# Shorter tail after the last attention pair: FFN hidden tiles in the idle exp-score banks, an earlier LN2 transpose, a later output step, and a new order at k = 10

A Trainium2 kernel in raw Bass, reviewed for correctness before it was run.

## The reference

~~~python
import numpy as np
import jax
import jax.numpy as jnp
def _softmax(x, axis=-1):
    return jax.nn.softmax(x, axis=axis)
def _gelu(x):
    return jax.nn.gelu(x, approximate=True)
def _silu(x):
    return jax.nn.silu(x)
def _sigmoid(x):
    return jax.nn.sigmoid(x)
def _layernorm(x, axis=-1, eps=1e-05):
    m = jnp.mean(x, axis=axis, keepdims=True)
    v = jnp.var(x, axis=axis, keepdims=True)
    return (x - m) / jnp.sqrt(v + eps)
def _scatter_add(tgt, idx, src, axis=0):
    return tgt.at[idx].add(src)
def _segment_sum(src, seg, n):
    return jax.ops.segment_sum(src, seg, n)
kernel_name = 'mk_xattn_ffn_d1_seqx_r8_799e19'
def setup_inputs(seed: int=0):
    np.random.seed(seed)
    _w = jnp.asarray
    def _rec_inputs():
        import jax
        import jax.numpy as jnp
        _rk = jax.random.key(seed)
        x = -0.0002928 + 1 * jax.random.normal(jax.random.fold_in(_rk, 1), (32, 64, 256), jnp.float32)
        _lenS = 64 - jax.random.randint(jax.random.fold_in(_rk, 7), (32,), 0, max(1, 64 // 4) + 1, jnp.int32)
        _lenS2 = 64 - jax.random.randint(jax.random.fold_in(_rk, 8), (32,), 0, max(1, 64 // 4) + 1, jnp.int32)
        _ctx_2048P = jax.random.normal(jax.random.fold_in(_rk, 11), (32, 16, 256), jnp.float32)
        _ctx_2048c = jax.random.dirichlet(jax.random.fold_in(_rk, 511), 0.3 * jnp.ones((16,), jnp.float32), (32, 64))
        _ctx_2048t = jnp.einsum('bsk,bkd->bsd', _ctx_2048c, _ctx_2048P)
        _ctx_2048t = _ctx_2048t * jax.lax.rsqrt(jnp.mean(jnp.square(_ctx_2048t)) + 1e-12) * 0.953939
        ctx_2048 = -1.39393e-06 + 0.999914 * (_ctx_2048t + 0.3 * jax.random.normal(jax.random.fold_in(_rk, 611), (32, 64, 256), jnp.float32))
        return (x, ctx_2048)
    x, ctx_2048 = _rec_inputs()
    def _L0_xattn_setup():
        import math
        import jax, jax.numpy as jnp
        import numpy as np
        N_HEADS = 8
        CHANNELS = 64
        K_CH = CHANNELS // N_HEADS
        THETA = 10000.0
        def _rope_freqs(length, dim):
            inv_freq = 1.0 / THETA ** (jnp.arange(0, dim, 2, dtype=jnp.float32) / dim)
            f = jnp.arange(length, dtype=jnp.float32)[:, None] * inv_freq[None, :]
            return jnp.concatenate([f, f], axis=-1)
        def _apply_rotary(pos, t):
            half = t.shape[-1] // 2
            rot = jnp.concatenate([-t[..., half:], t[..., :half]], axis=-1)
            return t * jnp.cos(pos) + rot * jnp.sin(pos)
        def _proj(inp, W, b):
            return jnp.einsum('oc,bct->bot', W, inp) + b[None, :, None]
        key = jax.random.key(seed)
        ks = jax.random.split(key, 10)
        B, C, T = (4, CHANNELS, 256)
        bound = math.sqrt(6.0 / (C + C))
        def w(k):
            return jax.random.uniform(k, (C, C), jnp.float32, -bound, bound)
        return {'x': jax.random.normal(ks[0], (B, C, T), jnp.float32), 'c': jax.random.normal(ks[1], (B, C, T), jnp.float32), 'Wq': w(ks[2]), 'bq': jnp.zeros((C,), jnp.float32), 'Wk': w(ks[3]), 'bk': jnp.zeros((C,), jnp.float32), 'Wv': w(ks[4]), 'bv': jnp.zeros((C,), jnp.float32), 'Wo': w(ks[5]), 'bo': jnp.zeros((C,), jnp.float32)}
    _L0_xattn_all = _L0_xattn_setup()
    _L0_xattn_in = {k: v for k, v in _L0_xattn_all.items() if k in ('Wq', 'bq', 'Wk', 'bk', 'Wv', 'bv', 'Wo', 'bo')}
    del _L0_xattn_all
    def _L0_ffn_setup():
        import jax, jax.numpy as jnp
        import numpy as np
        B, S, D, H = (8, 512, 256, 640)
        def ternarize_weight(w):
            abs_mean = jnp.maximum(jnp.mean(jnp.abs(w)), 1e-05)
            thr = 0.7 * abs_mean
            one = jnp.ones((), dtype=w.dtype)
            q = jnp.where(w > thr, one, jnp.where(w < -thr, -one, jnp.zeros((), dtype=w.dtype)))
            return w + jax.lax.stop_gradient(q * abs_mean - w)
        key = jax.random.key(seed)
        k1, k2, k3 = jax.random.split(key, 3)
        x = jax.random.normal(k1, (B, S, D), dtype=jnp.float32)
        w_fc = jax.random.normal(k2, (H, D), dtype=jnp.float32) / np.sqrt(D).astype(np.float32)
        w_proj = jax.random.normal(k3, (D, H), dtype=jnp.float32) / np.sqrt(H).astype(np.float32)
        return {'x': x, 'w_fc': w_fc, 'w_proj': w_proj}
    _L0_ffn_all = _L0_ffn_setup()
    _L0_ffn_in = {k: v for k, v in _L0_ffn_all.items() if k in ('w_fc', 'w_proj')}
    del _L0_ffn_all
    return {'x': x, 'ctx_2048': ctx_2048, 'L0_xattn_Wq': _L0_xattn_in['Wq'], 'L0_xattn_bq': _L0_xattn_in['bq'], 'L0_xattn_Wk': _L0_xattn_in['Wk'], 'L0_xattn_bk': _L0_xattn_in['bk'], 'L0_xattn_Wv': _L0_xattn_in['Wv'], 'L0_xattn_bv': _L0_xattn_in['bv'], 'L0_xattn_Wo': _L0_xattn_in['Wo'], 'L0_xattn_bo': _L0_xattn_in['bo'], 'L0_ffn_w_fc': _L0_ffn_in['w_fc'], 'L0_ffn_w_proj': _L0_ffn_in['w_proj']}
def reference(x, ctx_2048, L0_xattn_Wq, L0_xattn_bq, L0_xattn_Wk, L0_xattn_bk, L0_xattn_Wv, L0_xattn_bv, L0_xattn_Wo, L0_xattn_bo, L0_ffn_w_fc, L0_ffn_w_proj):
    import jax
    import jax.numpy as jnp
    def _L0_xattn_ref(x, c, Wq, bq, Wk, bk, Wv, bv, Wo, bo):
        import math
        import jax, jax.numpy as jnp
        import numpy as np
        N_HEADS = 8
        CHANNELS = 64
        K_CH = CHANNELS // N_HEADS
        THETA = 10000.0
        def _rope_freqs(length, dim):
            inv_freq = 1.0 / THETA ** (jnp.arange(0, dim, 2, dtype=jnp.float32) / dim)
            f = jnp.arange(length, dtype=jnp.float32)[:, None] * inv_freq[None, :]
            return jnp.concatenate([f, f], axis=-1)
        def _apply_rotary(pos, t):
            half = t.shape[-1] // 2
            rot = jnp.concatenate([-t[..., half:], t[..., :half]], axis=-1)
            return t * jnp.cos(pos) + rot * jnp.sin(pos)
        def _proj(inp, W, b):
            return jnp.einsum('oc,bct->bot', W, inp) + b[None, :, None]
        b, _, t_t = x.shape
        t_s = c.shape[2]
        q_emb = _rope_freqs(t_t, K_CH)
        k_emb = _rope_freqs(t_s, K_CH)
        def split_heads(t):
            return t.reshape(b, N_HEADS, K_CH, t.shape[2]).transpose(0, 1, 3, 2)
        q = split_heads(_proj(x, Wq, bq))
        k = split_heads(_proj(c, Wk, bk))
        v = split_heads(_proj(c, Wv, bv))
        q = _apply_rotary(q_emb, q)
        k = _apply_rotary(k_emb, k)
        scores = jnp.einsum('bhtc,bhsc->bhts', q, k) / math.sqrt(K_CH)
        p_attn = jax.nn.softmax(scores, axis=-1)
        out = jnp.einsum('bhts,bhsc->bhtc', p_attn, v)
        out = out.transpose(0, 1, 3, 2).reshape(b, N_HEADS * K_CH, t_t)
        return _proj(out, Wo, bo)
    def _L0_ffn_ref(x, w_fc, w_proj):
        import jax, jax.numpy as jnp
        import numpy as np
        B, S, D, H = (8, 512, 256, 640)
        def ternarize_weight(w):
            abs_mean = jnp.maximum(jnp.mean(jnp.abs(w)), 1e-05)
            thr = 0.7 * abs_mean
            one = jnp.ones((), dtype=w.dtype)
            q = jnp.where(w > thr, one, jnp.where(w < -thr, -one, jnp.zeros((), dtype=w.dtype)))
            return w + jax.lax.stop_gradient(q * abs_mean - w)
        h = jnp.einsum('bsd,hd->bsh', x, ternarize_weight(w_fc))
        h = jnp.square(jax.nn.relu(h))
        return jnp.einsum('bsh,dh->bsd', h, ternarize_weight(w_proj))
    x = x + _L0_xattn_ref(_layernorm(x, axis=-1), ctx_2048, L0_xattn_Wq, L0_xattn_bq, L0_xattn_Wk, L0_xattn_bk, L0_xattn_Wv, L0_xattn_bv, L0_xattn_Wo, L0_xattn_bo)
    x = x + _L0_ffn_ref(_layernorm(x, axis=-1), L0_ffn_w_fc, L0_ffn_w_proj)
    return x
_drawn_inputs = setup_inputs
def setup_inputs(seed=0):
    import zlib
    import numpy as np
    out = dict(_drawn_inputs(seed))
    spreads = {'L0_xattn_bq': (0.0, 0.286),
     'L0_xattn_bk': (0.0, 0.8),
     'L0_xattn_bv': (0.0, 0.1),
     'L0_xattn_bo': (0.0, 0.1)}
    factors = {}
    for name, (base, spread) in spreads.items():
        noise = np.random.default_rng([zlib.crc32(name.encode()), seed]).standard_normal(out[name].shape)
        drawn = base * np.exp(spread * noise) if base else spread * noise
        out[name] = jnp.asarray(drawn.astype(out[name].dtype))
    for name, factor in factors.items():
        out[name] = (out[name] * factor).astype(out[name].dtype)
    return out
~~~

## The kernel before

This version passed the check below.

Parts that the change does not touch are left out, as marked.

~~~python
from contextlib import ExitStack
import concourse.bass as bass
from concourse import mybir
F32 = mybir.dt.float32
BF16 = mybir.dt.bfloat16
F16 = mybir.dt.float16
ALU = mybir.AluOpType
ACT = mybir.ActivationFunctionType
AX_X = mybir.AxisListType.X
BATCHES, C, T = 32, 64, 256
HEADS = 8
KC = C // HEADS
HID = 640
PAIRS = BATCHES // 2
P = 128
G = 2 * HEADS
TT = T // P
HT = HID // P
PARTS = 3
ROWS = PARTS * PARTS * KC
MROWS = ROWS + PARTS
RING = 3
WARM = 3
FILL = 2
EPS = 1e-5
RELU_SCALE = 1.0 / 16.0
SCALE = float(KC) ** -0.5
ORDER = [0, 2, 4, 6, 1, 3, 5, 7]
SMALL = [
# ... lines 30 to 32 left out
FIRST_FULL, LOOP_STEPS = 6, 9
STEPS = PAIRS + 6
class Count:
    def __init__(self, j, c):
        self.j, self.c = j, c
    def back(self, d):
        return Count(self.j, self.c - d)
    @property
    def real(self):
        return not isinstance(self.j, int) or 0 <= self.c < PAIRS
    @property
    def slot(self):
        return self.c % RING
    def times(self, k, more):
        fixed = self.c * k + more
        return fixed if isinstance(self.j, int) else self.j * (RING * k) + fixed
    def turns(self, k, more=0):
        fixed = (self.c // RING + 1) * k + more
        return fixed if isinstance(self.j, int) else self.j * k + fixed
def is_first(n):
    return isinstance(n.j, int) and n.c == 0
def is_last(n):
    return isinstance(n.j, int) and n.c == PAIRS - 1
def user_before(user, s):
    users = next(users for users in SMALL if user in dict(users))
    at = [u for u, _ in users].index(user)
    line = [(u, s.back(lag)) for u, lag in users[:at]]
    for d in range(1, STEPS):
        line = [(u, s.back(d + lag)) for u, lag in users] + line
    return next(((u, n) for u, n in reversed(line) if n.real), None)
def run_steps(engine, step):
    for c in range(FIRST_FULL):
        step(Count(0, c))
    with engine.Fori(0, LOOP_STEPS // RING, 1) as j:
        for u in range(RING):
            step(Count(j, FIRST_FULL + u))
    for c in range(FIRST_FULL + LOOP_STEPS, STEPS):
        step(Count(0, c))
def xattn_ffn(nc, x, ctx_in, wq_bd, wk_bd, wv_bd, wo_bd, bq_col, bk_col, bv_col, bo_col, wfc_t, wproj_t,
              cos_t, sin_t, ident_t, out):
    with ExitStack() as ctx:
        def sb(name, shape, dt):
            return ctx.enter_context(nc.sbuf_tensor(name, shape, dt))
        def psum(name, shape, dt):
            return ctx.enter_context(nc.psum_tensor(name, shape, dt))
        def sem(name):
            return ctx.enter_context(nc.semaphore(name))
        spread = nc.dram_tensor("spread", [RING, 2, PARTS, P, T], BF16, kind="Internal").ap()
# ... lines 81 to 135 left out
        x2lo = sb("x2lo", [P, TT, P], F16)
        hid = sb("hid", [P, HT * P], F32)
        hid_sq = sb("hid_sq", [P, HT * P], F32)
        hid_hi = sb("hid_hi", [P, HT * P], F16)
        hid_lo = sb("hid_lo", [P, HT * P], F16)
        xout = sb("xout", [P, RING, T], F32)
        max_ps = psum("max_ps", [P, 2, TT, T], F32)
        exp_ps = psum("exp_ps", [P, RING, TT, T], F32)
        att_ps = psum("att_ps", [P, 2 * T], F32)
        small_ps = psum("small_ps", [P, 2, 2 * T], F32)
        def small(user):
            which = [user in dict(users) for users in SMALL].index(True)
            return small_ps[:, which, 0:T]
        s_early = sem("project_consts_loaded")
        s_const = sem("const_loaded")
# ... lines 151 to 186 left out
        s_mt = sem("max_turned")
        s_mk = sem("max_rows_kept")
        s_es = sem("exp_scores_made")
        s_ex = sem("probs_made")
        s_pv = sem("attended_made")
        s_raw = sem("raw_kept")
        s_at = sem("raw_turned")
        s_nm = sem("normalise_step")
        s_bk = sem("attended_turned")
        s_ak = sem("attended_kept")
        s_wo = sem("wo_made")
        s_xt = sem("x2_turned")
        s_xh = sem("x2_high")
        s_xl = sem("x2_low")
        s_hd = sem("hidden_made")
        s_hr = sem("hidden_kept")
        s_hh = sem("hidden_high")
        s_h2 = sem("hidden_squared")
        s_hl = sem("hidden_low")
        s_f2 = sem("ffn2_made")
        s_fin = sem("xout_made")
        taken = {"max0": (s_mk, 2, 1), "max1": (s_mk, 2, 2), "xT": (s_xl, 1, 1), "v": (s_vk, 2, 2),
                 "att0": (s_nm, 6, 3), "att1": (s_nm, 6, 6), "back": (s_ak, 1, 1), "wo": (s_ln2, 5, 1),
                 "k": (s_kq, 2, 1), "q": (s_kq, 2, 2), "hid0": (s_hr, 3, 1), "hid1": (s_hr, 3, 2),
                 "hid2": (s_hr, 3, 3), "ffn2": (s_fin, 1, 1)}
        block = ctx.enter_context(nc.Block())
        def times_cos(engine, n):
            engine.wait_ge(s_early, 16 * 6)
            engine.wait_ge(s_kq, n.times(2, 2))
            engine.tensor_tensor(qk_rot[:, n.slot, :, :], qk[:, n.slot, :, :],
                                 cos[:].unsqueeze(1).broadcast_to([P, 2, T]), ALU.mult).then_inc(s_rot, 1)
        def plus_swapped_times_sin(engine, n):
            engine.wait_ge(s_swap[n.slot], n.turns(32))
            engine.tensor_tensor(rot_sin[:], qk_swap[:, n.slot, :, :],
                                 sin[:].unsqueeze(1).broadcast_to([P, 2, T]), ALU.mult).then_inc(s_rot, 1)
            engine.wait_ge(s_rot, n.times(3, 2))
            engine.tensor_tensor(qk_rot[:, n.slot, :, :], qk_rot[:, n.slot, :, :], rot_sin[:], ALU.add)\
                .then_inc(s_rot, 1)
        def rest_of(engine, n):
            engine.wait_ge(s_hi, n.times(1, 1))
            engine.tensor_tensor(rest[:], qk_rot[:, n.slot, :, :], parts[:, n.slot, :, 0, :], ALU.subtract)\
                .then_inc(s_rest, 1)
        def low_part_of(engine, n):
# ... lines 230 to 234 left out
        def _(sp):
            def rows(dram, n):
                first = n.times(P, 0)
                if isinstance(first, int):
                    return dram[first:first + P, :]
                return dram[bass.ds(sp.snap(first), P), :]
            def load_x(n):
                if n.real:
                    x_rows = rows(x, n)
                    if not isinstance(n.j, int) or n.c >= RING:
                        sp.wait_ge(s_ln1, n.back(RING).times(4, 4))
                    sp.dma_start(xin[:, n.slot, :], x_rows).then_inc(s_xin[n.slot], 16)
            def load_ctx(n):
                if n.real:
                    ctx_rows = rows(ctx_in, n)
                    if not isinstance(n.j, int) or n.c >= RING:
                        sp.wait_ge(s_v, n.back(RING).times(1, 1))
                    sp.dma_start(cin[:, n.slot, :], ctx_rows).then_inc(s_cin[n.slot], 16)
# ... lines 253 to 255 left out
            load_ctx(Count(0, 0))
            for dst, src in ((wq[:], wq_bd), (bq[:], bq_col), (wk[:], wk_bd), (bk[:], bk_col),
                             (cos[:], cos_t), (sin[:], sin_t)):
                sp.dma_start(dst, src).then_inc(s_early, 16)
            load_x(Count(0, 1))
            load_ctx(Count(0, 1))
            sp.dma_start(wfc[:], wfc_t).then_inc(s_wload, 16)
            sp.dma_start(wproj[:], wproj_t).then_inc(s_wload, 16)
            def load_late():
                sp.wait_ge(s_fill, 2)
                sp.dma_start(k_rows[ROWS:MROWS, :, :, :].rearrange("p u g t -> p (u g) t"),
                             ones16[0:PARTS, :].unsqueeze(1).broadcast_to([PARTS, RING * G, T])).then_inc(s_rowones, 16)
                for dst, src in ((wv[:], wv_bd), (ident[:], ident_t), (wo[:], wo_bd), (bv[:], bv_col),
                                 (bo[:], bo_col)):
                    sp.dma_start(dst, src).then_inc(s_const, 16)
            def store_maxima(n, b):
                if not n.real:
                    return
                u = n.slot
                sp.wait_ge(s_mk, n.times(2, 1 + b))
# ... lines 276 to 329 left out
            for u in range(RING):
                sp.wait_ge(s_out[u], 16 + 16 * len(range(u, PAIRS, RING)))
        @block.gpsimd
        def _(pool):
# ... lines 334 to 346 left out
            def step(s):
# ... lines 348 to 360 left out
                if n.real and not is_last(n):
                    pool.wait_ge(s_hr, n.times(3, 3))
                    pool.tensor_tensor(hid_sq[:], hid[:], hid[:], ALU.mult).then_inc(s_h2, 1)
                    pool.wait_ge(s_h2, n.times(1, 1))
                    pool.wait_ge(s_hh, n.times(1, 1))
# ... lines 366 to 373 left out
        def _(act):
# ... lines 375 to 377 left out
            def keep_kq(n, which, made, user):
                if n.real:
                    src = small(user)
                    act.wait_ge(made, n.times(1, 1))
                    if which == 1 and (not isinstance(n.j, int) or n.c >= RING):
                        act.wait_ge(s_rot, n.back(RING).times(3, 3))
                    act.activation(qk[:, n.slot, which, :], src, ACT.Identity,
                                   bias=(bk if which else bq)[:, 0:1]).then_inc(s_kq, 1)
            def keep_v(n):
                if n.real:
                    if isinstance(n.j, int) and n.c == 0:
                        act.wait_ge(s_const, 16 * 5)
                        act.activation(ident16[:], ident[:], ACT.Copy).then_inc(s_id16, 1)
                    src = small("v")
                    act.wait_ge(s_v, n.times(1, 1))
                    if not isinstance(n.j, int) or n.c >= RING:
                        act.wait_ge(s_pv, n.back(RING).times(8, 8))
                    else:
                        act.wait_ge(s_columns, 3 + 3 * n.slot)
                    dst = values[:, n.slot, :, :, :].rearrange("p t g c -> p (t g c)")
                    for o in range(2):
                        act.activation(
                            dst.rearrange("p (m o c) -> p m o c", o=2, c=32)[:, :, o, 8 * o:8 * o + 8],
                            src.rearrange("p (m o c) -> p m o c", o=2, c=8)[:, :, o, :], ACT.Copy)\
                            .then_inc(s_vk, 1)
            def keep_max(n, b):
                if n.real:
                    src = small(f"max{b}")
                    act.wait_ge(s_mt, n.times(2, 1 + b))
                    if not isinstance(n.j, int) or n.c >= 1:
                        act.wait_ge(s_mrow[b][n.back(1).slot], n.back(1).turns(16))
                    turned = src[:, 0:P].bitcast(BF16)
                    act.activation(max_rows[:, b, :], turned[0:PARTS * HEADS, :], ACT.Copy).then_inc(s_mk, 1)
            def keep_raw(n, b):
                if n.real:
                    act.wait_ge(s_pv, n.times(8, 4 * b + 4))
                    if not isinstance(n.j, int) or n.c >= 1:
                        act.wait_ge(s_at, n.times(2, b - 1))
                    act.activation(raw[:, b, :], att_ps[:, 0:T], ACT.Copy).then_inc(s_raw, 1)
            def keep_attended(n):
                if n.real:
                    src = small("back")
                    act.wait_ge(s_bk, n.times(1, 1))
                    if not isinstance(n.j, int) or n.c >= 1:
                        act.wait_ge(s_wo, n.times(1, 0))
                    act.activation(attended[:], src, ACT.Copy).then_inc(s_ak, 1)
            def exp(n, k):
                if n.real:
                    act.wait_ge(s_es, n.times(G, k + 1))
                    if not isinstance(n.j, int) or n.c >= 1:
                        act.wait_ge(s_pv, n.times(8, -8 + 2 * (k // 4) + 2))
                    act.activation(probs[:, k, :, :], exp_ps[:, (n.slot + k) % RING, :, :], ACT.Exp, scale=SCALE)\
                        .then_inc(s_ex, 1)
            def high(n):
                if n.real:
                    act.wait_ge(s_rot, n.times(3, 3))
                    if not isinstance(n.j, int) or n.c >= RING:
                        act.wait_ge(s_wrote[n.slot], n.turns(16, -16))
                    act.activation(parts[:, n.slot, :, 0, :], qk_rot[:, n.slot, :, :], ACT.Copy).then_inc(s_hi, 1)
            def middle(n):
                if n.real:
                    act.wait_ge(s_rest, n.times(1, 1))
                    act.activation(parts[:, n.slot, :, 1, :], rest[:], ACT.Copy).then_inc(s_mid, 1)
            def relu(n, i):
                if n.real:
                    src = small(f"hid{i}")
                    act.wait_ge(s_hd, n.times(3, i + 1))
                    if i == 0 and (not isinstance(n.j, int) or n.c >= 1):
                        act.wait_ge(s_h2, n.times(1, 0))
                        act.wait_ge(s_hh, n.times(1, 0))
                    cols = T if i < 2 else P
                    act.activation(hid[:, i * T:i * T + cols], src[:, 0:cols], ACT.Relu,
                                   scale=RELU_SCALE).then_inc(s_hr, 1)
            def square(n):
                if n.real:
                    act.wait_ge(s_hr, n.times(3, 3))
                    if not isinstance(n.j, int) or n.c >= 1:
                        act.wait_ge(s_f2, n.times(1, 0))
                        act.wait_ge(s_hl, n.times(1, 0))
                    act.activation(hid_hi[:], hid[:], ACT.Square).then_inc(s_hh, 1)
            def x2_high(n):
                if n.real:
                    src = small("xT")
                    act.wait_ge(s_xt, n.times(1, 1))
                    if not isinstance(n.j, int) or n.c >= 1:
                        act.wait_ge(s_hd, n.times(3, 0))
                    act.activation(x2hi[:].rearrange("p a b -> p (a b)"), src, ACT.Copy).then_inc(s_xh, 1)
            def step(s):
                maxima_of, attending, ending = s.back(2), s.back(3), s.back(4)
                high(s.back(1))
                for k in range(G):
                    exp(attending, k)
                    if k == 1:
                        middle(s.back(1))
                        keep_v(maxima_of)
                    if k == 2:
                        keep_kq(s, 1, s_k, "k")
                    if k == 3:
                        keep_max(attending, 1)
                    if k == 4:
                        keep_raw(ending, 1)
                        keep_kq(s, 0, s_q, "q")
                    if k == 5:
                        x2_high(s.back(5))
                    if k == 7:
                        relu(s.back(5), 0)
                    if k == 9:
                        relu(s.back(5), 1)
                    if k == 10:
                        relu(s.back(5), 2)
                        keep_attended(ending)
                        square(s.back(5))
                    if k == 11:
                        keep_raw(attending, 0)
                    if k == 12:
                        keep_max(maxima_of, 0)
            run_steps(act, step)
        @block.vector
        def _(dve):
            def stats_of(src, at, done):
                dve.bn_stats(stats[:, at, :], src).then_inc(done, 1)
            def moments_of(n, at, done, k, first):
                dve.wait_ge(done, n.times(k, first + 1))
                dve.sem_inc(s_stats, 1)
                dve.bn_aggr(moments[:, at, :], stats[:, at, :]).then_inc(done, 1)
            def var_eps_of(n, at, done, k, first):
                dve.wait_ge(done, n.times(k, first + 2))
                dve.tensor_scalar(var_eps[:, at:at + 1], moments[:, at, 1:2], EPS, None, ALU.add)\
                    .then_inc(done, 1)
            def normalised(n, src, at, dst, done, made):
                dve.wait_ge(made, n.times(1, 1))
                dve.tensor_scalar(dst, src, moments[:, at, 0:1], rstd[:, at:at + 1], ALU.subtract, ALU.mult)\
                    .then_inc(done, 1)
            def ln1(n, i):
                if n.real:
# ... lines 513 to 519 left out
                    if i == 3:
                        if not isinstance(n.j, int) or n.c >= RING:
                            dve.wait_ge(s_q, n.back(RING).times(1, 1))
                        normalised(n, xin[:, n.slot, :], 0, xnorm[:, n.slot, :], s_ln1, s_pow1)
            def ln2(n, i):
                if n.real:
                    u = n.slot
                    if i == 0:
                        src = small("wo")
                        dve.wait_ge(s_wo, n.times(1, 1))
                        dve.wait_ge(s_xres[u], n.turns(16))
                        dve.scalar_tensor_tensor(out=x2[:, u, :], in0=src, scalar=out_bias[:, 0:1],
                                                 in1=xres[:, u, :], op0=ALU.add, op1=ALU.add).then_inc(s_ln2, 1)
                    if i == 1:
# ... lines 534 to 539 left out
                    if i == 4:
                        if not isinstance(n.j, int) or n.c >= 1:
                            dve.wait_ge(s_xt, n.times(1, 0))
                        normalised(n, x2[:, u, :], 1, x2norm[:], s_ln2, s_pow2)
            def x2_low(n):
                if n.real:
                    src = small("xT")
                    dve.wait_ge(s_xh, n.times(1, 1))
                    if not isinstance(n.j, int) or n.c >= 1:
                        dve.wait_ge(s_hd, n.times(3, 0))
                    dve.tensor_tensor(x2lo[:].rearrange("p a b -> p (a b)"), src,
                                      x2hi[:].rearrange("p a b -> p (a b)"), ALU.subtract).then_inc(s_xl, 1)
            def head_max(n, k):
# ... lines 553 to 580 left out
            def divide(n, b):
                if n.real:
                    src = small(f"att{b}")
                    heads = src.rearrange("p (m o c) -> p m o c", o=4, c=KC)
                    dve.wait_ge(s_nm, n.times(6, 3 * b + 1))
                    if not isinstance(n.j, int) or n.c >= 1:
                        dve.wait_ge(s_bk, n.times(1, 0))
                    half_heads = HEADS // 2
                    for t in range(TT):
                        at = slice(t * half_heads, (t + 1) * half_heads)
                        dve.tensor_tensor(
# ... lines 592 to 594 left out
                            .broadcast_to([P, half_heads, 2, KC]), ALU.mult).then_inc(s_nm, 1)
            def finish(n):
                if n.real:
                    u = n.slot
                    src = small("ffn2")
                    dve.wait_ge(s_f2, n.times(1, 1))
                    dve.wait_ge(s_out[u], n.turns(16))
                    dve.scalar_tensor_tensor(out=xout[:, u, :], in0=src, scalar=fscale[:, 1:2], in1=x2[:, u, :],
                                             op0=ALU.mult, op1=ALU.add).then_inc(s_fin, 1)
            def hidden_low(n):
                dve.wait_ge(s_hr, n.times(3, 3))
                dve.tensor_tensor(hid_sq[:], hid[:], hid[:], ALU.mult).then_inc(s_h2, 1)
                dve.wait_ge(s_h2, n.times(1, 1))
                dve.wait_ge(s_hh, n.times(1, 1))
# ... lines 609 to 629 left out
            def make_ternary(i):
                w, w3 = ((wfc, fc3), (wproj, proj3))[i]
                flat, flat3 = (t[:].rearrange("p a b -> p (a b)") for t in (w, w3))
                dve.wait_ge(s_prep, 6 + 2 * i)
                dve.tensor_scalar(below[:], flat, wnthr[:, i:i + 1], None, ALU.is_lt).then_inc(s_prep, 1)
                dve.wait_ge(s_prep, 7 + 2 * i)
                dve.scalar_tensor_tensor(out=flat3, in0=flat, scalar=wthr[:, i:i + 1], in1=below[:],
                                         op0=ALU.is_gt, op1=ALU.subtract).then_inc(s_prep, 1)
            def step(s):
                maxima_of, attending, ending = s.back(2), s.back(3), s.back(4)
                if isinstance(s.j, int) and s.c == 1:
                    rest_of(dve, s.back(1))
                    low_part_of(dve, s.back(1))
                    prepare_sums()
                split_max(attending, 1, 0)
                split_max(attending, 1, 1)
                split_max(attending, 1, 2)
                for k in range(G):
                    head_max(maxima_of, k)
                    if k == 0:
                        split_max(attending, 1, 3)
                        finish(s.back(6))
                    if k == 1:
                        ln2(s.back(5), 4)
                    if k == 5:
                        x2_low(s.back(5))
                    if k in (1, 2, 3):
                        ln1(s.back(-1), k - 1)
                    if k == 7:
                        if is_last(s.back(5)):
                            hidden_low(s.back(5))
                        invert(ending, 1)
                    if k == 8:
                        divide(ending, 1)
                        split_max(maxima_of, 0, 0)
                    if k == 9:
                        split_max(maxima_of, 0, 1)
                    if k == 10:
                        split_max(maxima_of, 0, 2)
                    if k == 11:
                        split_max(maxima_of, 0, 3)
                    if k in (12, 13, 14, 15):
                        ln2(ending, k - 12)
                    if k == 9:
                        ln1(s.back(-1), 3)
                        if isinstance(s.j, int) and s.c == 1:
                            prepare_means()
                            for i in range(2):
                                make_ternary(i)
                    if k == 14:
                        invert(attending, 0)
                divide(attending, 0)
                if is_first(s):
                    times_cos(dve, s)
# ... lines 684 to 688 left out
        def _(pe):
            def claim(user, s):
                before = user_before(user, s)
                if before:
                    user_left, n = before
                    done, for_a_pair, at = taken[user_left]
                    pe.wait_ge(done, n.times(for_a_pair, at))
                return small(user)
            def make_k(s):
                if s.real:
                    dst = claim("k", s)
                    pe.wait_ge(s_cin[s.slot], s.turns(16))
                    pe.matmul(dst, wk[:], cin[:, s.slot, :], start=True, stop=True).then_inc(s_k, 1)
            def make_v(n, s):
                if n.real:
                    dst = claim("v", s)
                    for t in range(TT):
                        mm = pe.matmul(dst[:, t * P:(t + 1) * P], cin[:, n.slot, t * P:(t + 1) * P], wv[:],
                                       start=True, stop=True)
                    mm.then_inc(s_v, 1)
            def make_q(s):
                if s.real:
                    dst = claim("q", s)
                    pe.wait_ge(s_ln1, s.times(4, 4))
                    pe.matmul(dst, wq[:], xnorm[:, s.slot, :], start=True, stop=True).then_inc(s_q, 1)
            def turn_max(n, b, s):
                if n.real:
                    turned = claim(f"max{b}", s)[:, 0:P].bitcast(BF16)
                    if isinstance(n.j, int) and n.c == 0:
                        pe.wait_ge(s_id16, 1)
                    pe.wait_ge(s_mc, n.times(8, 4 * b + 4))
# ... lines 720 to 723 left out
            def max_scores(n, k):
                if n.real:
                    u, g = n.slot, k // HEADS * HEADS + ORDER[k % HEADS]
                    if k == 0:
                        pe.wait_ge(s_rows[u], n.turns(64))
                    if k >= 2 or not isinstance(n.j, int) or n.c >= 1:
                        pe.wait_ge(s_mx, n.times(G, k - 1))
                    for t in range(TT):
# ... lines 732 to 734 left out
            def exp_scores(n, k):
                if n.real:
                    u, g = n.slot, k // HEADS * HEADS + ORDER[k % HEADS]
                    if k % HEADS == 0:
                        pe.wait_ge(s_mrow[k // HEADS][u], n.turns(16))
                    if k >= RING or not isinstance(n.j, int) or n.c >= 1:
                        pe.wait_ge(s_ex, n.times(G, k + 1 - RING))
                    for t in range(TT):
                        mm = pe.matmul(exp_ps[:, (u + k) % RING, t, :], k_rows[0:MROWS, u, g, t * P:(t + 1) * P],
                                       q_rows[0:MROWS, u, g, :], start=True, stop=True)
                    mm.then_inc(s_es, 1)
            def attend(n, part):
                if n.real:
                    quad, t = part // 2, part % 2
                    b, odd = quad // 2, quad % 2
                    if t == 0:
                        pe.wait_ge(s_ex, n.times(G, 4 * quad + 4))
                    if part == 0:
                        pe.wait_ge(s_vk, n.times(2, 2))
                        if isinstance(n.j, int) and n.c == 0:
                            pe.wait_ge(s_prep, 2)
                    if part == 4 or part == 0 and (not isinstance(n.j, int) or n.c >= 1):
                        pe.wait_ge(s_raw, n.times(2, b))
                    for j in range(4):
# ... lines 759 to 762 left out
                    mm.then_inc(s_pv, 1)
            def turn(dst, parts_in, done):
                for t in range(TT):
                    mm = pe.transpose(dst[:, t * P:(t + 1) * P], parts_in[t], ident[:])
                mm.then_inc(done, 1)
            def turn_raw(n, b, s):
                if n.real:
                    dst = claim(f"att{b}", s)
                    pe.wait_ge(s_raw, n.times(2, b + 1))
                    turn(dst, [raw[:, b, t * P:(t + 1) * P] for t in range(TT)], s_at)
            def turn_back(n, s):
                if n.real:
                    dst = claim("back", s)
                    pe.wait_ge(s_nm, n.times(6, 6))
                    turn(dst, [by_target[:, t, :, :].rearrange("p b c -> p (b c)") for t in range(TT)], s_bk)
            def project_out(n, s):
                if n.real:
                    dst = claim("wo", s)
                    pe.wait_ge(s_ak, n.times(1, 1))
                    pe.matmul(dst, wo[:], attended[:], start=True, stop=True).then_inc(s_wo, 1)
            def turn_x2(n, s):
                if n.real:
                    dst = claim("xT", s)
                    pe.wait_ge(s_ln2, n.times(5, 5))
                    turn(dst, [x2norm[:, t * P:(t + 1) * P] for t in range(TT)], s_xt)
            def hidden(n, i, s):
                if n.real:
                    dst = claim(f"hid{i}", s)
                    if i == 0:
                        pe.wait_ge(s_xl, n.times(1, 1))
                        if isinstance(n.j, int) and n.c == 0:
                            pe.wait_ge(s_prep, 10)
                    for h in range(2 * i, min(2 * i + 2, HT)):
                        at = (h - 2 * i) * P
                        for m, (t, half) in enumerate((t, half) for half in (x2hi, x2lo) for t in range(TT)):
                            mm = pe.matmul(dst[:, at:at + P], fc3[:, t, h * P:(h + 1) * P],
                                           half[:, t, :], start=(m == 0), stop=(m == 3))
                    mm.then_inc(s_hd, 1)
            def ffn2(n, s):
                if n.real:
                    dst = claim("ffn2", s)
                    pe.wait_ge(s_hh, n.times(1, 1))
                    for m, (h, half) in enumerate((h, half) for half in (hid_hi, hid_lo) for h in range(HT)):
                        if m == HT:
                            pe.wait_ge(s_hl, n.times(1, 1))
                        mm = pe.matmul(dst, half[:, h * P:(h + 1) * P], proj3[:, h, :],
                                       start=(m == 0), stop=(m == 2 * HT - 1))
                    mm.then_inc(s_f2, 1)
            pe.wait_ge(s_early, 16 * 6)
            def totals():
                pe.wait_ge(s_const, 16 * 5)
                pe.wait_ge(s_ones, 1)
                pe.wait_ge(s_wred, 2)
                pe.matmul(att_ps[:, 0:2], ones[:], wsum[:], start=True, stop=True)
                pe.matmul(att_ps[:, 4:5], wo[:], bv[:], start=True, stop=True).then_inc(s_wtot, 1)
            def keep_clock():
                for i in range(WARM):
                    pe.matmul(exp_ps[:, 0, :, :].rearrange("p a b -> p (a b)"), ones[:],
                              wfc[:, 0, 0:2 * T], start=True, stop=True)
            def step(s):
                maxima_of, attending, ending, feeding = s.back(2), s.back(3), s.back(4), s.back(5)
                for k in range(G):
                    if k in (0, 2, 4):
                        attend(ending, 5 + k // 2)
                    if k in (7, 8, 10, 11, 14):
                        attend(attending, (7, 8, 10, 11, 14).index(k))
                    exp_scores(attending, k)
                    max_scores(maxima_of, k)
                    if k == 1:
                        make_v(maxima_of, s)
                    if k == 2:
                        make_k(s)
                    if k == 3:
                        turn_max(attending, 1, s)
                    if k == 4:
                        make_q(s)
                        if isinstance(s.j, int) and s.c == 1:
                            totals()
                            keep_clock()
                    if isinstance(s.j, int) and s.c == 2:
                        for i in range(FILL):
                            for t in range(TT):
                                pe.matmul(exp_ps[:, i % RING, t, :], q_rows[0:ROWS, 0, 0, 0:P], k_rows[0:ROWS, 0, 0, :],
                                      start=True, stop=True)
                    if k == 5:
                        turn_x2(feeding, s)
                    if k == 7:
                        hidden(feeding, 0, s)
                        turn_raw(ending, 1, s)
                    if k == 9:
                        hidden(feeding, 1, s)
                    if k == 10:
                        hidden(feeding, 2, s)
                        turn_back(ending, s)
                    if k == 12:
                        project_out(ending, s)
                        turn_max(maxima_of, 0, s)
                    if k == 14:
                        turn_raw(attending, 0, s)
                    if k == 15:
                        ffn2(feeding, s)
            run_steps(pe, step)
def kernel(x, ctx_2048, L0_xattn_Wq, L0_xattn_bq, L0_xattn_Wk, L0_xattn_bk, L0_xattn_Wv, L0_xattn_bv,
           L0_xattn_Wo, L0_xattn_bo, L0_ffn_w_fc, L0_ffn_w_proj):
    import numpy as np
    import concourse.bacc as bacc
    from concourse.bass_utils import run_bass_kernel_spmd
    def by_channel(w):
        t = np.zeros((2, C, KC, 2, HEADS), np.float32)
        for b in range(2):
            t[b, :, :, b, :] = np.asarray(w).reshape(HEADS, KC, C).transpose(2, 1, 0)
        return t.reshape(P, P)
    def bias_by_channel(v):
        t = np.zeros((KC, 2, HEADS), np.float32)
        for b in range(2):
            t[:, b, :] = np.asarray(v).reshape(HEADS, KC).transpose(1, 0)
        return t.reshape(P, 1)
    wv_bd = np.zeros((2, C, 2, C), np.float32)
    wo_bd = np.zeros((2, C, 2, C), np.float32)
# ... lines 882 to 889 left out
    angle = (np.arange(T, dtype=np.float32)[None, :] * np.tile(inv, 2)[:, None]).astype(np.float32)
# ... lines 891 to 905 left out
    args = [nc.dram_tensor(f"in_{name}", a.shape, F32, kind="ExternalInput").ap() for name, a in arrays.items()]
    out = nc.dram_tensor("out_x", (BATCHES * C, T), F32, kind="ExternalOutput").ap()
    xattn_ffn(nc, *args, out)
    r = run_bass_kernel_spmd(nc, [{f"in_{name}": a for name, a in arrays.items()}], core_ids=[0])
    return r.results[0]["out_x"].reshape(BATCHES, C, T)
~~~

## The change

Once the last pair's heads are finished, the three `exp_ps` banks stand idle. The hidden tiles of the last two pairs move there, so their matmuls no longer queue behind each other and behind the FFN output in a single small bank. In those tail steps the x2 transpose and its high half move from k = 5 to k = 1, and `finish` of the pair before moves behind `x2_low`, which shortens the critical chain. In every step `turn_back` and `keep_attended` now go ahead of hidden tile 2, so the attention output reaches the output projection sooner.

~~~diff
--- before.py
+++ after.py
@@ -50,8 +50,10 @@
         fixed = (self.c // RING + 1) * k + more
         return fixed if isinstance(self.j, int) else self.j * k + fixed
 def is_first(n):
     return isinstance(n.j, int) and n.c == 0
+def no_heads_after(n):
+    return isinstance(n.j, int) and n.c >= PAIRS - 2
 def is_last(n):
     return isinstance(n.j, int) and n.c == PAIRS - 1
 def user_before(user, s):
     users = next(users for users in SMALL if user in dict(users))
@@ -204,8 +206,10 @@
         s_h2 = sem("hidden_squared")
         s_hl = sem("hidden_low")
         s_f2 = sem("ffn2_made")
         s_fin = sem("xout_made")
+        def hidden_bank(n, i):
+            return exp_ps[:, i, 0, :] if no_heads_after(n) else small(f"hid{i}")
         taken = {"max0": (s_mk, 2, 1), "max1": (s_mk, 2, 2), "xT": (s_xl, 1, 1), "v": (s_vk, 2, 2),
                  "att0": (s_nm, 6, 3), "att1": (s_nm, 6, 6), "back": (s_ak, 1, 1), "wo": (s_ln2, 5, 1),
                  "k": (s_kq, 2, 1), "q": (s_kq, 2, 2), "hid0": (s_hr, 3, 1), "hid1": (s_hr, 3, 2),
                  "hid2": (s_hr, 3, 3), "ffn2": (s_fin, 1, 1)}
@@ -439,9 +443,9 @@
                     act.wait_ge(s_rest, n.times(1, 1))
                     act.activation(parts[:, n.slot, :, 1, :], rest[:], ACT.Copy).then_inc(s_mid, 1)
             def relu(n, i):
                 if n.real:
-                    src = small(f"hid{i}")
+                    src = hidden_bank(n, i)
                     act.wait_ge(s_hd, n.times(3, i + 1))
                     if i == 0 and (not isinstance(n.j, int) or n.c >= 1):
                         act.wait_ge(s_h2, n.times(1, 0))
                         act.wait_ge(s_hh, n.times(1, 0))
@@ -464,10 +468,13 @@
                     act.activation(x2hi[:].rearrange("p a b -> p (a b)"), src, ACT.Copy).then_inc(s_xh, 1)
             def step(s):
                 maxima_of, attending, ending = s.back(2), s.back(3), s.back(4)
                 high(s.back(1))
+                turn_at = 5 if s.back(3).real else 1
                 for k in range(G):
                     exp(attending, k)
+                    if k == turn_at:
+                        x2_high(s.back(5))
                     if k == 1:
                         middle(s.back(1))
                         keep_v(maxima_of)
                     if k == 2:
@@ -476,17 +483,15 @@
                         keep_max(attending, 1)
                     if k == 4:
                         keep_raw(ending, 1)
                         keep_kq(s, 0, s_q, "q")
-                    if k == 5:
-                        x2_high(s.back(5))
                     if k == 7:
                         relu(s.back(5), 0)
                     if k == 9:
                         relu(s.back(5), 1)
                     if k == 10:
+                        keep_attended(ending)
                         relu(s.back(5), 2)
-                        keep_attended(ending)
                         square(s.back(5))
                     if k == 11:
                         keep_raw(attending, 0)
                     if k == 12:
@@ -647,13 +652,16 @@
                 for k in range(G):
                     head_max(maxima_of, k)
                     if k == 0:
                         split_max(attending, 1, 3)
-                        finish(s.back(6))
+                        if attending.real:
+                            finish(s.back(6))
                     if k == 1:
                         ln2(s.back(5), 4)
                     if k == 5:
                         x2_low(s.back(5))
+                        if not attending.real:
+                            finish(s.back(6))
                     if k in (1, 2, 3):
                         ln1(s.back(-1), k - 1)
                     if k == 7:
                         if is_last(s.back(5)):
@@ -786,9 +794,13 @@
                     pe.wait_ge(s_ln2, n.times(5, 5))
                     turn(dst, [x2norm[:, t * P:(t + 1) * P] for t in range(TT)], s_xt)
             def hidden(n, i, s):
                 if n.real:
-                    dst = claim(f"hid{i}", s)
+                    if no_heads_after(n):
+                        pe.wait_ge(s_ex, G * PAIRS)
+                    else:
+                        claim(f"hid{i}", s)
+                    dst = hidden_bank(n, i)
                     if i == 0:
                         pe.wait_ge(s_xl, n.times(1, 1))
                         if isinstance(n.j, int) and n.c == 0:
                             pe.wait_ge(s_prep, 10)
@@ -820,8 +832,9 @@
                     pe.matmul(exp_ps[:, 0, :, :].rearrange("p a b -> p (a b)"), ones[:],
                               wfc[:, 0, 0:2 * T], start=True, stop=True)
             def step(s):
                 maxima_of, attending, ending, feeding = s.back(2), s.back(3), s.back(4), s.back(5)
+                turn_at = 5 if s.back(3).real else 1
                 for k in range(G):
                     if k in (0, 2, 4):
                         attend(ending, 5 + k // 2)
                     if k in (7, 8, 10, 11, 14):
@@ -843,18 +856,18 @@
                         for i in range(FILL):
                             for t in range(TT):
                                 pe.matmul(exp_ps[:, i % RING, t, :], q_rows[0:ROWS, 0, 0, 0:P], k_rows[0:ROWS, 0, 0, :],
                                       start=True, stop=True)
-                    if k == 5:
+                    if k == turn_at:
                         turn_x2(feeding, s)
                     if k == 7:
                         hidden(feeding, 0, s)
                         turn_raw(ending, 1, s)
                     if k == 9:
                         hidden(feeding, 1, s)
                     if k == 10:
+                        turn_back(ending, s)
                         hidden(feeding, 2, s)
-                        turn_back(ending, s)
                     if k == 12:
                         project_out(ending, s)
                         turn_max(maxima_of, 0, s)
                     if k == 14:
~~~

## The check

The check is the build for the chip, then a run in the instruction-level simulator with its race detector on. The run must end, and the outputs must be finite and agree with the reference within bounds. The ways it can end:

A. it passes
B. a data race: two accesses to the same memory (SBUF, PSUM or DRAM) that nothing orders, a PSUM bank conflict among them
C. a semaphore race: a wait that different increments can meet, or an increment or clear that is not ordered with a wait and can change what the wait sees
D. deadlock or hang: instructions wait on each other for ever, whether the build finds the cycle, the simulator stops, or the run times out
E. NaN or inf turns up in an output or on the way
F. wrong values: finite, but they differ from the reference by more than the check allows
G. a read of memory that was never written or still holds another tile's data, or an access out of bounds
H. the build refuses the kernel: no space, an operand or instruction that the hardware rules do not allow, or a check of the builder such as low-precision accumulation
I. the chip stops the program with an error

## The review, before the run

**Where the new branches apply.** `STEPS` is 22. Steps 0-5 and 15-21 are unrolled, and 6-14 run in the loop. `no_heads_after(n)` holds for real pairs 14 and 15, fed at steps 19 and 20. Loop counts have a register `j`, so they keep the old path. `attending` is not real from step 19, so `turn_at` is 1 and `finish` sits at k = 5 in steps 19-21. In steps 0-2 the affected pairs are not real, so each output is finished exactly once.

**`exp_ps` reuse: safe.**
- `exp_ps[:, i, 0, :]` is half of bank i, 256 fp32, which fits each hidden tile.
- `pe.wait_ge(s_ex, G * PAIRS)` waits for 256, which is every exp.
- Pair 15 overwrites pair 14's tiles only after `ffn2(14)`, whose `s_hh` wait follows all three relus of pair 14.

**Order at k = 10: safe if `hid*` and `back` use different banks.** `SMALL` is not shown. `turn_back` then needs only `divide(ending, 1)` at DVE k = 8. PE has already issued max scores 0-10 by then, so no cycle forms. If hid2 stood before back in one list, PE would hang.

**Early transpose: safe.** At step 19, v, k, max1 and q are not real, so the claim order holds. `turn_x2(14)` needs `s_ln2` 75 from DVE k = 1, which no longer stands behind `finish`. `x2_high(15)` waits for `s_hd` 45, already reached. `hidden_low(15)` at step 20 waits for relu 2, and `keep_attended(16)` is not real there.

**Small bank of `ffn2`: least trust.** PE writes it in `ffn2(n)` and DVE reads it in `finish(n)`. Before the change, `claim("hid0", s)` in the tail found the previous step's ffn2 and waited for `s_fin`. Each later claim rested on that one through hid1 and hid2. Tail hidden tiles no longer claim, yet `SMALL` and `user_before` still list them as users of the bank. `claim("ffn2", s)` therefore finds hid2 of the same pair and waits for `s_hr`, which now says only that an exp bank was read. The `s_fin` wait has vanished.

- **Step 19, `ffn2(14)` against `finish(13)`.** These are ordered by chance. `turn_back(15)` waits for `s_nm` 96, raised by `divide(15, 1)` at DVE k = 8, after `finish(13)` at k = 5.
- **Step 20, `ffn2(15)` against `finish(14)`.** `ending` is 16, so there is no `turn_back` or `project_out`. PE's waits are:
  - `s_ln2` 80 and `s_xl` 16, both raised before `finish(14)`, which stands after `x2_low(15)` at k = 5;
  - `s_ex` 256;
  - `s_hr` 48 and `s_hh` 16, both from ACT.

ACT's own waits are `s_hd`, `s_h2` 15, `s_hh` 15, `s_f2` 15 and `s_hl` 15. None follows `finish(14)`.

The first wait that does is `s_hl` 16, from `hidden_low(15)` at DVE k = 7. It stands at `if m == HT`, after five matmuls have written `dst`, the first with `start=True`. Those writes to `small_ps[:, which, 0:T]` have no order against the DVE read of pair 14's result.

In time the read probably comes first, because PE must still do three hidden tiles and ACT four activations. That is timing, not synchronisation. The Trainium skill's page "PSUM — Partial Sum Buffer" says a TensorE write meeting a VectorE access in one bank and quadrant is a hardware error, not a stall. A detector that follows semaphores should report the pair. PE waiting for `s_fin` >= 15 before `ffn2(15)` would close it.

**Numerics.** Operands, scales and accumulation groups are unchanged.

Chances: A 19%, B 68%, C 2%, D 7%, E 1%, F 1%, G 1%, H 1%, I 0%.

Forecast: B

## The result

The version failed with a data race.

~~~text
PsumBankConflict: PSUM bank conflict (core 0): PE WRITE(small_ps) and the earlier DVE READ(small_ps) both use PSUM bank 7, partitions 0-31, and nothing orders them: the earlier instruction is DVE instruction #672 and engine PE is only synchronized with DVE instructions through #671. Two engines may not access one 2048-byte PSUM bank within the same 32-partition quadrant at the same time, reads included and whether or not their bytes overlap (here partitions 0-127 on DVE and 0-127 on PE): the bank is one single-ported RAM per partition and the hardware does not arbitrate. On trn2 the NEFF runs to completion and NRT reports TRAINIUM_NC_ERROR_TYPE_PSUM_COLLISION (NRT_EXEC_COMPLETED_WITH_ERR, code 1004), a colliding read can return corrupted data and a colliding Activation or DVE write is mostly dropped; measured for every pairing of a PE write, an Activation read or write and a DVE read or write in one block, clean across quadrants and across banks. Order the two with a semaphore wait, or put them on different banks. (neuron-cc's scheduler fences such pairs, in a pass concourse does not run; Tile serializes the accesses to each PSUM bank.)
Prior Instruction I-3011 : DVE TensorScalarPtr wait:S[out_free2]>=80 out=[dt.float32@xout_set+512:[[768, 128], [1, 256]]] in=[dt.float32@small_ps_set+512:[[1024, 128], [1, 256]], dt.float32@fscale_set+1:[[2, 128], [1, 1]], dt.float32@x2_set+512:[[768, 128], [1, 256]]] op0=AluOpType.mult reverse0=False op1=AluOpType.add reverse1=False apply_transpose=False is_tensor_scalar_addr=False is_scalar_tensor_tensor=True is_tensor_tensor_scan=False negate_second_output=False  update:S[xout_made]++1
Current Instruction I-5452 :  PE Matmult wait:S[hidden_high]>=16 out=[dt.float32@small_ps_set+512:[[1024, 128], [1, 256]]] in=[dt.float16@proj3_set:[[1280, 128], [1, 256]], dt.float16@hid_hi_set:[[640, 128], [1, 128]]] start_tensor_calc=True stop_tensor_calc=False tile_size=(128, 128) tile_position=(0, 0) 
~~~

## The repair

A later version passed the same check. Against the failing version:

~~~diff
--- before.py
+++ after.py
@@ -55,19 +55,20 @@
     return isinstance(n.j, int) and n.c >= PAIRS - 2
 def is_last(n):
     return isinstance(n.j, int) and n.c == PAIRS - 1
 def user_before(user, s):
     users = next(users for users in SMALL if user in dict(users))
     at = [u for u, _ in users].index(user)
     line = [(u, s.back(lag)) for u, lag in users[:at]]
     for d in range(1, STEPS):
         line = [(u, s.back(d + lag)) for u, lag in users] + line
-    return next(((u, n) for u, n in reversed(line) if n.real), None)
+    return next(((u, n) for u, n in reversed(line)
+                 if n.real and not (u.startswith("hid") and no_heads_after(n))), None)
 def run_steps(engine, step):
     for c in range(FIRST_FULL):
         step(Count(0, c))
     with engine.Fori(0, LOOP_STEPS // RING, 1) as j:
         for u in range(RING):
             step(Count(j, FIRST_FULL + u))
     for c in range(FIRST_FULL + LOOP_STEPS, STEPS):
         step(Count(0, c))
 def xattn_ffn(nc, x, ctx_in, wq_bd, wk_bd, wv_bd, wo_bd, bq_col, bk_col, bv_col, bo_col, wfc_t, wproj_t,
~~~

## Why

**Which instructions collide.** The DVE instruction in the message writes `xout_set+512`. With `T` at 256, that is slot 2. It waits for `out_free2` at 80, and `n.turns(16)` equals 80 only for `n.c // RING` = 4, so with slot 2 the pair is 14. This is `finish(14)`, issued at step 20.

The PE instruction waits for `hidden_high>=16`, reads `hid_hi` and `proj3` from their starts, and has `start_tensor_calc=True`. It is the first matmul of `ffn2(15)`, also at step 20. Both address `small_ps` at 512, its second bank, which the tool calls bank 7.

**How the order was lost.** `finish(14)` must read pair 14's FFN result before `ffn2(15)` overwrites it. Before the change, `hidden` claimed the bank through `claim(f"hid{i}", s)`. In the tail, where the k and q users are not real, the claim of hid0 came to the previous step's ffn2 and waited for `s_fin`. The claim of ffn2 then waited only for `s_hr`, because the earlier claim stood in the same PE stream.

For pairs 14 and 15 the change replaces that claim with `pe.wait_ge(s_ex, G * PAIRS)` and moves the tiles to `exp_ps`. `user_before` was left alone and still names hid2 of the same pair as the last user of the small bank. `claim("ffn2", s)` therefore waits for `s_hr` at 48, which proves only that `exp_ps` was read. PE has no wait left on `s_fin` for `finish(14)`.

**Why nothing else covered it.** The same change moves `finish(s.back(6))` from k = 0 to k = 5, behind `x2_low`, when `attending` is not real. By code order, a finish at k = 0 would stand before `ln2(15, 4)` and `x2_low(15)`, and PE's wait for `s_xl` at 16 would have covered it (not run). In its new place it follows the last DVE instruction that PE has waited for. That fits the message's "only synchronized with DVE instructions through #671", with the reader at #672. The later wait on `s_hl` stands at `m == HT`, after five matmuls of `ffn2(15)`.

**The repair.** One condition in `user_before` does the work: `not (u.startswith("hid") and no_heads_after(n))`. Hidden tiles that no longer live in the small bank are skipped in the search for its last user. At step 20 the k and q users are not real, so the search reaches ffn2 of pair 14. `taken["ffn2"]` then gives `s_fin` at `times(1, 1)` = 15, which `finish(14)` raises. At step 19 the same rule gives `ffn2(14)` a direct wait on `finish(13)`.

This cures the fault: the write is ordered behind the read by the reader's own semaphore. Loop counts and pairs up to 13 are untouched, because `no_heads_after` is false for them. The other lines in the repair's diff are context. The version with it passed, so the moved `finish`, the earlier transpose, the new order at k = 10 and the use of `exp_ps` needed no change for this check.

**Not settled.** The contents of `SMALL` are left out, so the search order rests on the message and on the repair passing. No run shows whether the two accesses would overlap in time, and undoing only the move of `finish` was not run.

## On a chip

It could do harm: the Trainium skill's page "PSUM — Partial Sum Buffer" says that a TensorE write meeting a VectorE read in the same bank and quadrant is not arbitrated, ends with status 1004 and can return wrong data to the read. If PE ran ahead altogether, `finish(14)` would read pair 15's partial sums, as the code shows. Whether the accesses really meet depends on timing that no run shows: PE still has three hidden tiles to make after `s_xl`.

## The review in hindsight

The review was right in letter, place and pair. The deciding step was to ask what each claim stood for after the move: "`claim("ffn2", s)` therefore finds hid2 of the same pair and waits for `s_hr`, which now says only that an exp bank was read." It then listed most of the waits of PE and ACT at step 20, nearly all with their values, and compared them with the place of `finish(14)` in the DVE stream. It left out PE's claim of xT and ACT's waits on `s_xt` and `s_hr`, none of which orders the read. That separated step 20 from step 19, where `turn_back(15)` still gives an order. It also saw that the wait on `s_hl` comes five matmuls too late.

The remedy it named, PE waiting for `s_fin` at 15 before `ffn2(15)`, is the wait that the repair produces through `user_before`. It listed the new place of `finish` among the reasons, but did not say outright that at k = 0 the wait on `s_xl` would have covered the read.

## What to carry to other kernels

When a tile moves out of a shared PSUM bank, take it out of the list from which the bank's waits are computed as well. A wait on a user that no longer touches the bank need not cover the bank's last real reader, here on another engine. When such a claim disappears, find out which later writers rested on it through program order, and search again for the last real reader. If the same change moves that reader later in its engine's stream, check that a semaphore which the writer waits for is still raised by it or after it.
